# A change to a kernel

A Trainium2 kernel in Tile for eight cores. Each change is traced through the code before it is run; then its result is given, and at the end why.

## The inputs

From the reference program:

~~~python
kernel_name = 'mk_seq_preln_d1_jaxref_r8_ee266e'
~~~

The reference program's inputs, by name, type and shape, before any split over the cores:

~~~text
L0_attn_x: bfloat16 [16, 256, 256]
L0_attn_w_q_down: bfloat16 [192, 256]
L0_attn_q_norm_w: bfloat16 [192]
L0_attn_w_q_nope: bfloat16 [2048, 192]
L0_attn_w_q_rope: bfloat16 [1024, 192]
L0_attn_w_kv_down: bfloat16 [64, 256]
L0_attn_kv_norm_w: bfloat16 [64]
L0_attn_w_k_nope: bfloat16 [2048, 64]
L0_attn_w_v_up: bfloat16 [2048, 64]
L0_attn_w_k_rope: bfloat16 [64, 256]
L0_attn_w_o: bfloat16 [256, 2048]
L0_ffn_up_kernel: bfloat16 [256, 1024]
L0_ffn_up_bias: bfloat16 [1024]
L0_ffn_down_kernel: bfloat16 [1024, 256]
L0_ffn_down_bias: bfloat16 [256]
~~~

## The kernel

This version passes the check below. Lines that stand in the diff are not repeated here, as marked.

~~~python
import numpy as np
import ml_dtypes
import concourse.bass as bass
import concourse.tile as tile
from concourse import mybir
from concourse.kernels.custom_comms.mesh import tile_mesh_allgather_device
ALL = ("core_a", "core_b", "hbm")
GROUPS = [list(range(8))]
F32 = mybir.dt.float32
BF = mybir.dt.bfloat16
I32 = mybir.dt.int32
U16 = mybir.dt.uint16
AF = mybir.ActivationFunctionType
OP = mybir.AluOpType
AX = mybir.AxisListType
SHIFT = 55.0
SCALE = 192.0 ** -0.5
def input_shard_spec():
    return {
        "L0_attn_x": (ALL, None, None),
        "L0_attn_w_v_up": (ALL, None),
        "L0_attn_w_o": (None, ALL),
        "L0_ffn_up_kernel": (None, ALL),
        "L0_ffn_down_kernel": (ALL, None),
    }
def _tables():
    inv = 1.0 / 10000.0 ** (np.arange(0, 64, 2, dtype=np.float32) / 64.0)
    fr = np.arange(256, dtype=np.float32)[:, None] * inv[None, :]
    cos, sin = np.cos(fr), np.sin(fr)
# ... lines 30 to 44 stand in the diff
        tc.psum_pool(name="ps_s", bufs=2) as ps_s,
        tc.psum_pool(name="ps_o", bufs=2) as ps_o,
        tc.psum_pool(name="ps_m", bufs=2) as ps_m,
# ... lines 48 to 214 stand in the diff
        scl = C([128, 16], F32, "scl")
# ... lines 216 to 242 stand in the diff
            wt_[:].rearrange("p a b -> p (a b)").bitcast(U16),
            0x8000,
            g4[:].rearrange("p a b -> p (a b)").bitcast(U16),
# ... lines 246 to 352 stand in the diff
                pu = psm([128, 2, 256], F32, "pu")
                for i in range(2):
# ... lines 355 to 367 stand in the diff
            eng = nc.sync if r % 2 else nc.scalar
            eng.dma_start(
                out=out[2 * r:2 * r + 2, :, :].rearrange("b (s p) h -> p (b s) h", p=128),
                in_=yall[:, r, :].rearrange("p (t h) -> p t h", t=4),
            )
~~~

## The check

Each version is built for the chip and then run in the instruction-level simulator with its race detector on. The run must end, and the outputs must be finite and agree with the reference within bounds. A version can fail by a data race, a semaphore race, a deadlock, NaN or inf, wrong values, a read of memory that it has not written, or a refusal by the build. The simulator fills memory that was never written with NaN and refuses most reads of bytes that still belong to an earlier tile. Tile gives a tile its slot at its first write; tiles of one tag take their slots in the order in which the code first writes them, while other ready work may be reordered; a deadlock over slots is found when the kernel is built. The race detector takes semaphore waits and drains, with what follows from them, as order. Queue order serves between TensorE's matmuls and transposes, except in the row-tile case below; on another engine it does not order a compute instruction's write after an earlier compute instruction's read, whatever the distance. It also counts as data races, when nothing orders them, two engines on one PSUM bank and 32-partition quadrant, reads included; two matmuls from different row tiles of one tiling mode into one bank and quadrant; and two Pool instructions in which different Q7 cores both read or both write the same 16 partitions, the cores being counted from each operand's start partition. A wait on an engine's compute instruction covers its earlier compute instructions. Most reads of SBUF or PSUM bytes last written under another tensor's name are refused, padding included.

## Change 1, to the kernel above

~~~diff
--- before.py
+++ after.py
@@ -30,15 +30,16 @@
     q = np.stack([np.tile(cos.T, (4, 1)), np.tile(sin.T, (4, 1))], axis=1)
     k = np.stack([cos.reshape(2, 128, 32), sin.reshape(2, 128, 32)], axis=0)
     k = k.transpose(2, 1, 0, 3)
-    return q.astype(ml_dtypes.bfloat16), np.ascontiguousarray(k).astype(np.float32)
+    k = np.ascontiguousarray(k).astype(np.float32).reshape(128, 128)
+    first = np.concatenate([np.eye(128).astype(ml_dtypes.bfloat16), k.view(ml_dtypes.bfloat16)], axis=1)
+    return np.ascontiguousarray(first), q.astype(ml_dtypes.bfloat16)
 def kernel(tc, ins, outs):
     nc = tc.nc
     out = outs[0]
     x = ins["L0_attn_x"]
-    qtab_np, ktab_np = _tables()
+    cst_np, qtab_np = _tables()
+    cst_d = nc.inline_tensor(cst_np, name="cst")
     qtab_d = nc.inline_tensor(qtab_np, name="qtab")
-    ktab_d = nc.inline_tensor(ktab_np, name="ktab")
-    ident_d = nc.inline_tensor(np.eye(128).astype(ml_dtypes.bfloat16), name="ident")
     with (
         tc.sbuf_pool(name="const", bufs=1) as cp,
         tc.sbuf_pool(name="work", bufs=2) as wk,
@@ -48,167 +49,228 @@
     ):
         def C(shape, dt, name):
             return cp.tile(shape, dt, name=name)
-        ident = C([128, 128], BF, "ident")
+        def psm(shape, dt, name):
+            return ps_m.tile(shape, dt, name=name, tag="m")
+        cst = C([128, 384], BF, "cst")
+        ident = cst[:, 0:128]
+        ktab = cst[:, 128:384].bitcast(F32).rearrange("p (t c d) -> p t c d", t=2, c=2)
         x_sb = C([128, 4, 256], BF, "x_sb")
-        nat0 = C([128, 256], BF, "nat0")
-        nat1 = C([64, 256], BF, "nat1")
-        nat2 = C([128, 256], BF, "nat2")
-        wq = C([128, 16, 192], BF, "wq")
-        wk_ = C([128, 16, 64], BF, "wk_")
+        natq = C([96, 2, 256], BF, "natq")
+        natk = C([128, 256], BF, "natk")
+        wq = C([128, 8, 2, 192], BF, "wq")
+        wk_ = C([128, 8, 2, 64], BF, "wk_")
         wr = C([128, 8, 192], BF, "wr")
         qtab = C([128, 2, 256], BF, "qtab_sb")
-        ktab = C([128, 2, 2, 32], F32, "ktab_sb")
-        vecs = C([12, 128], BF, "vecs")
+        nw = C([128, 256], BF, "nw")
+        upb = C([8, 128], BF, "upb")
         upw = C([128, 2, 128], BF, "upw")
         dnw = C([128, 256], BF, "dnw")
         wv = C([128, 2, 64], BF, "wv")
         wo = C([128, 2, 256], BF, "wo")
         dbias = C([128, 256], BF, "dbias")
+        def row(name, n):
+            return ins[name][:].rearrange("(a b) -> a b", a=1).broadcast_to([128, n])
         xr = x[:, :, :].rearrange("b (s p) h -> p (b s) h", p=128)
         nc.sync.dma_start(out=x_sb[:, 0:2, :], in_=xr[:, 0:2, :])
-        nc.scalar.dma_start(out=ident[:], in_=ident_d[:, :])
-        nc.sync.dma_start(out=nat0[:], in_=ins["L0_attn_w_q_down"][0:128, :])
-        nc.scalar.dma_start(out=nat1[:], in_=ins["L0_attn_w_q_down"][128:192, :])
-        nc.sync.dma_start(out=nat2[0:64, :], in_=ins["L0_attn_w_kv_down"][:, :])
-        nc.scalar.dma_start(out=nat2[64:128, :], in_=ins["L0_attn_w_k_rope"][:, :])
+        nc.scalar.dma_start(out=cst[:], in_=cst_d[:, :])
+        nc.sync.dma_start(out=natq[:], in_=ins["L0_attn_w_q_down"][:, :].rearrange("(a p) h -> p a h", p=96))
+        nc.sync.dma_start(out=natk[0:64, :], in_=ins["L0_attn_w_kv_down"][:, :])
+        nc.sync.dma_start(out=natk[64:128, :], in_=ins["L0_attn_w_k_rope"][:, :])
         nc.sync.dma_start(out=x_sb[:, 2:4, :], in_=xr[:, 2:4, :])
-        nc.gpsimd.dma_start(out=wq[:], in_=ins["L0_attn_w_q_nope"][:, :].rearrange("(h d) q -> d h q", d=128))
-        nc.scalar.dma_start(out=wk_[:], in_=ins["L0_attn_w_k_nope"][:, :].rearrange("(h d) q -> d h q", d=128))
-        nc.sync.dma_start(out=wr[:], in_=ins["L0_attn_w_q_rope"][:, :].rearrange("(j r) q -> r j q", r=128))
-        nc.scalar.dma_start(out=ktab[:], in_=ktab_d[:, :, :, :])
-        nc.scalar.dma_start(out=qtab[:], in_=qtab_d[:, :, :])
-        nc.gpsimd.memset(vecs[:], 0.0)
-        qn, kvn = ins["L0_attn_q_norm_w"], ins["L0_attn_kv_norm_w"]
-        nc.sync.dma_start(out=vecs[0:8, :], in_=ins["L0_ffn_up_bias"][:].rearrange("(a b) -> a b", a=8))
-        nc.sync.dma_start(out=vecs[8:9, :], in_=qn[0:128].rearrange("(a b) -> a b", a=1))
-        nc.sync.dma_start(out=vecs[9:10, 0:64], in_=qn[128:192].rearrange("(a b) -> a b", a=1))
-        nc.sync.dma_start(out=vecs[10:11, 0:64], in_=kvn[:].rearrange("(a b) -> a b", a=1))
-        nc.sync.dma_start(out=vecs[10:11, 64:128], in_=kvn[:].rearrange("(a b) -> a b", a=1))
-        nc.gpsimd.dma_start(out=upw[:], in_=ins["L0_ffn_up_kernel"][:, :].rearrange("(k p) f -> p k f", p=128))
-        nc.gpsimd.dma_start(out=dnw[:], in_=ins["L0_ffn_down_kernel"][:, :])
-        nc.gpsimd.dma_start(out=wv[:], in_=ins["L0_attn_w_v_up"][:, :].rearrange("(h v) l -> v h l", v=128))
-        nc.gpsimd.dma_start(out=wo[:], in_=ins["L0_attn_w_o"][:, :].rearrange("(k p) v -> p k v", p=128))
-        nc.gpsimd.dma_start(
-            out=dbias[:],
-            in_=ins["L0_ffn_down_bias"][:].rearrange("(a b) -> a b", a=1).broadcast_to([128, 256]),
-        )
+        nc.sync.dma_start(out=wr[:], in_=ins["L0_attn_w_q_rope"][:, :].rearrange("(r j) q -> r j q", j=8))
+        nc.sync.dma_start(out=nw[:, 0:192], in_=row("L0_attn_q_norm_w", 192))
+        nc.sync.dma_start(out=nw[:, 192:256], in_=row("L0_attn_kv_norm_w", 64))
+        nc.sync.dma_start(out=wq[:], in_=ins["L0_attn_w_q_nope"][:, :].rearrange("(h p e) q -> p h e q", p=128, e=2))
+        nc.sync.dma_start(out=wk_[:], in_=ins["L0_attn_w_k_nope"][:, :].rearrange("(h p e) q -> p h e q", p=128, e=2))
+        nc.sync.dma_start(out=qtab[:], in_=qtab_d[:, :, :])
+        nc.sync.dma_start(out=upw[:], in_=ins["L0_ffn_up_kernel"][:, :].rearrange("(k p) f -> p k f", p=128))
+        nc.sync.dma_start(out=dnw[:], in_=ins["L0_ffn_down_kernel"][:, :])
+        nc.sync.dma_start(out=wo[:], in_=ins["L0_attn_w_o"][:, :].rearrange("(k p) v -> p k v", p=128))
+        nc.sync.dma_start(out=wv[:], in_=ins["L0_attn_w_v_up"][:, :].rearrange("(h v) l -> v h l", v=128))
+        nc.sync.dma_start(out=upb[:], in_=ins["L0_ffn_up_bias"][:].rearrange("(a b) -> a b", a=8))
+        nc.sync.dma_start(out=dbias[:], in_=row("L0_ffn_down_bias", 256))
         nshift = C([128, 1], F32, "nshift")
         nc.vector.memset(nshift[:], -SHIFT)
-        eps5 = C([128, 1], F32, "eps5")
-        nc.vector.memset(eps5[:], 1e-5)
-        eps6 = C([128, 1], F32, "eps6")
-        nc.vector.memset(eps6[:], 1e-6)
         nhalf = C([128, 4], F32, "nhalf")
-        nc.vector.memset(nhalf[:], -0.5)
-        def psm(shape, dt, name):
-            return ps_m.tile(shape, dt, name=name, tag="m")
-        vps = psm([128, 12], BF, "vps")
-        nc.tensor.transpose(vps[:], vecs[:], ident[0:12, 0:12])
-        vcol = C([128, 12], F32, "vcol")
-        nc.vector.tensor_copy(vcol[:], vps[:])
-        kscale = C([128, 1], F32, "kscale")
-        nc.vector.memset(kscale[:], 1.0)
-        nc.vector.tensor_copy(kscale[64:128, :], vcol[64:128, 10:11])
-        wT = C([128, 2, 320], BF, "wT")
-        for kk in range(2):
-            p = psm([128, 320], BF, "wTp")
-            cs = slice(kk * 128, kk * 128 + 128)
-            nc.tensor.transpose(p[:, 0:128], nat0[:, cs], ident[:])
-            nc.tensor.transpose(p[:, 128:192], nat1[:, cs], ident[0:64, 0:64])
-            nc.tensor.transpose(p[:, 192:320], nat2[:, cs], ident[:])
-            nc.scalar.copy(wT[:, kk, :], p[:])
-        def ln_rows(src, dst_bf, eps_t, idx, use_pool):
-            st = wk.tile([128, 6], F32, name="st")
-            mv = wk.tile([128, 2], F32, name="mv")
-            rs = wk.tile([128, 1], F32, name="rs")
-            nc.vector.bn_stats(st[:], src)
-            nc.vector.bn_aggr(mv[:], st[:])
-            if use_pool:
-                t = wk.tile([128, 1], F32, name="lt")
-                nc.vector.tensor_scalar(t[:], mv[:, 1:2], 1e-5, None, op0=OP.add)
-                nc.gpsimd.tensor_tensor(rs[:], t[:], nhalf[:, 0:1], op=OP.pow)
-            else:
-                t = wk.tile([128, 1], F32, name="lt")
-                nc.scalar.activation(t[:], mv[:, 1:2], AF.Ln, bias=eps_t[:], scale=1.0)
-                nc.scalar.activation(rs[:], t[:], AF.Exp, scale=-0.5)
-            nc.vector.tensor_scalar(dst_bf, src, mv[:, 0:1], rs[:], op0=OP.subtract, op1=OP.mult)
+        nc.gpsimd.memset(nhalf[:], -0.5)
+        kt_tok = C([128, 4, 129], BF, "kt_tok")
+        nc.gpsimd.memset(kt_tok[:, :, 128:129], 1.0)
+        def rsqrt_cols(dst, src, n, eps):
+            nc.gpsimd.tensor_scalar(dst, src, eps, None, op0=OP.add)
+            nc.gpsimd.tensor_tensor(dst, dst, nhalf[:, 0:n], op=OP.pow)
+        st = C([128, 4, 6], F32, "st")
+        mv = C([128, 4, 2], F32, "mv")
+        rs1 = C([128, 4], F32, "rs1")
+        xn = C([128, 4, 256], BF, "xn")
         xnT = C([128, 2, 512], BF, "xnT")
         cqT0 = C([128, 512], BF, "cqT0")
         cqT1 = C([64, 512], BF, "cqT1")
         Kp = C([128, 512], BF, "Kp")
-        kt_tok = C([128, 4, 129], BF, "kt_tok")
-        nc.vector.memset(kt_tok[:, :, 128:129], 1.0)
-        for t in range(4):
-            ts = slice(t * 128, t * 128 + 128)
-            xn = wk.tile([128, 256], BF, name="xn")
-            ln_rows(x_sb[:, t, :], xn[:], eps5, t, False)
-            p = psm([128, 2, 128], BF, "xnTp")
-            for kk in range(2):
-                nc.tensor.transpose(p[:, kk, :], xn[:, kk * 128:kk * 128 + 128], ident[:])
-            nc.vector.tensor_copy(xnT[:, :, ts], p[:])
-            pr = psm([128, 320], F32, "pr")
-            for kk in range(2):
-                nc.tensor.matmul(pr[:], lhsT=xnT[:, kk, ts], rhs=wT[:, kk, :], start=(kk == 0), stop=(kk == 1))
-            ss = wk.tile([128, 2], F32, name="ss")
-            sl = wk.tile([128, 2], F32, name="sl")
-            rr = wk.tile([128, 2], F32, name="rr")
-            junk = wk.tile([128, 192], BF, name="junk")
-            nc.scalar.activation(junk[:], pr[:, 0:192], AF.Square, scale=192.0 ** -0.5, accum_out=ss[:, 0:1])
-            nc.scalar.activation(junk[:, 0:64], pr[:, 192:256], AF.Square, scale=0.125, accum_out=ss[:, 1:2])
-            nc.scalar.activation(sl[:], ss[:], AF.Ln, bias=eps6[:], scale=1.0)
-            nc.scalar.activation(rr[:], sl[:], AF.Exp, scale=-0.5)
-            cq = wk.tile([128, 192], BF, name="cq")
-            nc.vector.tensor_scalar(cq[:], pr[:, 0:192], rr[:, 0:1], None, op0=OP.mult)
-            nc.vector.tensor_scalar(kt_tok[:, t, 64:128], pr[:, 192:256], rr[:, 1:2], None, op0=OP.mult)
-            m1 = wk.tile([128, 2, 32], F32, name="m1")
-            m2 = wk.tile([128, 2, 32], F32, name="m2")
-            prk = pr[:, 256:320].rearrange("p (a d) -> p a d", a=2)
-            cosb = ktab[:, t % 2, 0:1, :].broadcast_to([128, 2, 32])
-            sinb = ktab[:, t % 2, 1:2, :].broadcast_to([128, 2, 32])
-            nc.vector.tensor_tensor(m1[:], prk, cosb, op=OP.mult)
-            nc.vector.tensor_tensor(m2[:], prk, sinb, op=OP.mult)
-            nc.vector.tensor_tensor(kt_tok[:, t, 0:32], m1[:, 0, :], m2[:, 1, :], op=OP.subtract)
-            nc.vector.tensor_tensor(kt_tok[:, t, 32:64], m1[:, 1, :], m2[:, 0, :], op=OP.add)
-            p2 = psm([128, 3, 128], BF, "p2")
-            nc.tensor.transpose(p2[:, 0, :], cq[:, 0:128], ident[:])
-            nc.tensor.transpose(p2[0:64, 1, :], cq[:, 128:192], ident[:])
-            nc.tensor.transpose(p2[:, 2, :], kt_tok[:, t, 0:128], ident[:])
-            nc.vector.tensor_copy(cqT0[:, ts], p2[:, 0, :])
-            nc.vector.tensor_copy(cqT1[:, ts], p2[0:64, 1, :])
-            nc.vector.tensor_scalar(Kp[:, ts], p2[:, 2, :], kscale[:], None, op0=OP.mult)
+        ss = C([128, 4, 2], F32, "ss")
+        rr = C([128, 4, 2], F32, "rr")
+        wT = C([128, 2, 320], BF, "wT")
+        junk = C([128, 192], BF, "junk")
+        def ln1(b):
+            for t in (2 * b, 2 * b + 1):
+                nc.vector.bn_stats(st[:, t, :], x_sb[:, t, :])
+                nc.vector.bn_aggr(mv[:, t, :], st[:, t, :])
+            rsqrt_cols(rs1[:, 2 * b:2 * b + 2], mv[:, 2 * b:2 * b + 2, 1], 2, 1e-5)
+            for t in (2 * b, 2 * b + 1):
+                nc.vector.tensor_scalar(xn[:, t, :], x_sb[:, t, :], mv[:, t, 0:1], rs1[:, t:t + 1], op0=OP.subtract, op1=OP.mult)
+        ln1(0)
+        for kk in range(2):
+            p = psm([128, 320], BF, "wTp")
+            cs = slice(kk * 128, kk * 128 + 128)
+            for a in range(2):
+                nc.tensor.transpose(p[:, a * 96:a * 96 + 96], natq[:, a, cs], ident[0:96, 0:96])
+            nc.tensor.transpose(p[:, 192:320], natk[:, cs], ident)
+            nc.scalar.copy(wT[:, kk, :], p[:])
+        ln1(1)
+        R0 = C([128, 2, 16, 4, 8], BF, "R0")
+        R1 = C([64, 2, 16, 4, 8], BF, "R1")
+        def rope_weights():
+            pb = ps_s.tile([128, 2, 8, 128], BF, name="pb", tag="s")
+            for j in range(8):
+                nc.tensor.transpose(pb[:, 0, j, :], wr[:, j, 0:128], ident)
+            for j in range(8):
+                nc.tensor.transpose(pb[0:64, 1, j, :], wr[:, j, 128:192], ident)
+            s0 = pb[:, 0, :, :].rearrange("p j (h a d) -> p a h d j", h=16, a=2)
+            s1 = pb[0:64, 1, :, :].rearrange("p j (h a d) -> p a h d j", h=16, a=2)
+            nc.scalar.copy(R0[:, 0], s0[:, 0])
+            nc.scalar.copy(R0[:, 1], s0[:, 1])
+            nc.scalar.copy(R1[:, 0], s1[:, 0])
+            nc.vector.tensor_copy(R1[:, 1], s1[:, 1])
+        def proj(b):
+            bs = slice(b * 256, b * 256 + 256)
+            T = (2 * b, 2 * b + 1)
+            p = psm([128, 2, 256], BF, "xnTp")
+            for i, t in enumerate(T):
+                for kk in range(2):
+                    nc.tensor.transpose(p[:, kk, i * 128:i * 128 + 128], xn[:, t, kk * 128:kk * 128 + 128], ident)
+            nc.scalar.copy(xnT[:, :, bs], p[:])
+            pr = ps_s.tile([128, 2, 512], F32, name="pr", tag="s")
+            for i, t in enumerate(T):
+                for kk in range(2):
+                    nc.tensor.matmul(pr[:, i, 0:320], lhsT=xnT[:, kk, t * 128:t * 128 + 128], rhs=wT[:, kk, :], start=(kk == 0), stop=(kk == 1))
+            for i, t in enumerate(T):
+                nc.scalar.activation(junk[:, 0:192], pr[:, i, 0:192], AF.Square, scale=192.0 ** -0.5, accum_out=ss[:, t, 0:1])
+                nc.scalar.activation(junk[:, 0:64], pr[:, i, 192:256], AF.Square, scale=0.125, accum_out=ss[:, t, 1:2])
+            s2 = ss[:, 2 * b:2 * b + 2, :].rearrange("p t c -> p (t c)")
+            r2 = rr[:, 2 * b:2 * b + 2, :].rearrange("p t c -> p (t c)")
+            rsqrt_cols(r2, s2, 4, 1e-6)
+            m1 = wk.tile([128, 2, 2, 32], F32, name="m1")
+            m2 = wk.tile([128, 2, 2, 32], F32, name="m2")
+            for i in range(2):
+                prk = pr[:, i, 256:320].rearrange("p (a d) -> p a d", a=2)
+                cosb = ktab[:, i, 0:1, :].broadcast_to([128, 2, 32])
+                sinb = ktab[:, i, 1:2, :].broadcast_to([128, 2, 32])
+                nc.vector.tensor_tensor(m1[:, i], prk, cosb, op=OP.mult)
+                nc.vector.tensor_tensor(m2[:, i], prk, sinb, op=OP.mult)
+            kk_ = kt_tok[:, 2 * b:2 * b + 2, :]
+            nc.gpsimd.tensor_tensor(kk_[:, :, 0:32], m1[:, :, 0, :], m2[:, :, 1, :], op=OP.subtract)
+            nc.gpsimd.tensor_tensor(kk_[:, :, 32:64], m1[:, :, 1, :], m2[:, :, 0, :], op=OP.add)
+            p2 = psm([128, 3, 256], BF, "p2")
+            for i, t in enumerate(T):
+                cq = wk.tile([128, 192], BF, name="cq")
+                nc.vector.scalar_tensor_tensor(cq[:], pr[:, i, 0:192], rr[:, t, 0:1], nw[:, 0:192], op0=OP.mult, op1=OP.mult)
+                nc.vector.scalar_tensor_tensor(kt_tok[:, t, 64:128], pr[:, i, 192:256], rr[:, t, 1:2], nw[:, 192:256], op0=OP.mult, op1=OP.mult)
+                ts = slice(i * 128, i * 128 + 128)
+                nc.tensor.transpose(p2[:, 0, ts], cq[:, 0:128], ident)
+                nc.tensor.transpose(p2[0:64, 1, ts], cq[:, 128:192], ident)
+                nc.tensor.transpose(p2[:, 2, ts], kt_tok[:, t, 0:128], ident)
+            nc.vector.tensor_copy(cqT0[:, bs], p2[:, 0, :])
+            nc.scalar.copy(cqT1[:, bs], p2[0:64, 1, :])
+            nc.scalar.copy(Kp[:, bs], p2[:, 2, :])
         M0 = C([128, 1024], BF, "M0")
         M1 = C([64, 1024], BF, "M1")
-        for hh in range(2):
+        def absorbed_weights(hh):
             pa = ps_s.tile([128, 2, 512], F32, name="pa", tag="s")
             for h in range(8):
                 H = hh * 8 + h
-                nc.tensor.matmul(pa[:, 0, h * 64:h * 64 + 64], lhsT=wq[:, H, 0:128], rhs=wk_[:, H, :], start=True, stop=True)
-                nc.tensor.matmul(pa[0:64, 1, h * 64:h * 64 + 64], lhsT=wq[:, H, 128:192], rhs=wk_[:, H, :], start=True, stop=True)
-            nc.scalar.activation(M0[:, hh * 512:hh * 512 + 512], pa[:, 0, :], AF.Copy, scale=vcol[:, 8:9])
-            nc.scalar.activation(M1[:, hh * 512:hh * 512 + 512], pa[0:64, 1, :], AF.Copy, scale=vcol[0:64, 9:10])
-        R0 = C([128, 2, 16, 32], BF, "R0")
-        R1 = C([64, 2, 16, 32], BF, "R1")
-        for jj in range(2):
-            pb = ps_s.tile([128, 2, 4, 128], BF, name="pb", tag="s")
-            for j in range(4):
-                J = jj * 4 + j
-                nc.tensor.transpose(pb[:, 0, j, :], wr[:, J, 0:128], ident[:])
-                nc.tensor.transpose(pb[0:64, 1, j, :], wr[:, J, 128:192], ident[:])
-            s0 = pb[:, 0, :, :].rearrange("p j (h a d) -> p (j h) a d", h=2, a=2)
-            s1 = pb[0:64, 1, :, :].rearrange("p j (h a d) -> p (j h) a d", h=2, a=2)
+                ps = slice(64 * (H % 2), 64 * (H % 2) + 64)
+                for e in range(2):
+                    nc.tensor.matmul(pa[:, 0, h * 64:h * 64 + 64], lhsT=wq[ps, H // 2, e, 0:128], rhs=wk_[ps, H // 2, e, :], start=(e == 0), stop=(e == 1))
+                for e in range(2):
+                    nc.tensor.matmul(pa[0:64, 1, h * 64:h * 64 + 64], lhsT=wq[ps, H // 2, e, 128:192], rhs=wk_[ps, H // 2, e, :], start=(e == 0), stop=(e == 1))
+            nc.scalar.copy(M0[:, hh * 512:hh * 512 + 512], pa[:, 0, :])
+            nc.vector.tensor_copy(M1[:, hh * 512:hh * 512 + 512], pa[0:64, 1, :])
+        Qps, abs_, t1s, t3s = [], [], [], []
+        for b in range(2):
+            Qps.append(C([128, 16, 256], BF, f"Qp{b}"))
+            abs_.append(C([128, 2, 4, 256], BF, f"ab{b}"))
+            t1s.append(C([128, 4, 256], BF, f"t1{b}"))
+            t3s.append(C([128, 4, 256], BF, f"t3{b}"))
+        def rope_mm(b, g):
+            bs = slice(b * 256, b * 256 + 256)
+            pr2 = psm([128, 2, 256], F32, "pr2")
             for a in range(2):
-                nc.vector.tensor_scalar(R0[:, a, jj * 8:jj * 8 + 8, :], s0[:, :, a, :], vcol[:, 8:9], None, op0=OP.mult)
-                nc.vector.tensor_scalar(R1[:, a, jj * 8:jj * 8 + 8, :], s1[:, :, a, :], vcol[0:64, 9:10], None, op0=OP.mult)
+                l0 = R0[:, a, 4 * g:4 * g + 4].rearrange("p h d j -> p (h d j)")
+                l1 = R1[:, a, 4 * g:4 * g + 4].rearrange("p h d j -> p (h d j)")
+                nc.tensor.matmul(pr2[:, a, :], lhsT=l0, rhs=cqT0[:, bs], start=True, stop=False)
+                nc.tensor.matmul(pr2[:, a, :], lhsT=l1, rhs=cqT1[:, bs], start=False, stop=True)
+            nc.scalar.copy(abs_[b][:, :, g, :], pr2[:])
+        def rope_rot(b, g2):
+            gs = slice(2 * g2, 2 * g2 + 2)
+            A, B = abs_[b][:, 0, gs, :], abs_[b][:, 1, gs, :]
+            t1, t3 = t1s[b], t3s[b]
+            cosb = qtab[:, 0:1, :].broadcast_to([128, 2, 256])
+            sinb = qtab[:, 1:2, :].broadcast_to([128, 2, 256])
+            t2 = wk.tile([128, 2, 256], BF, name="t2")
+            t4 = wk.tile([128, 2, 256], BF, name="t4")
+            nc.vector.tensor_tensor(t1[:, gs], A, cosb, op=OP.mult)
+            nc.vector.tensor_tensor(t2[:], B, sinb, op=OP.mult)
+            nc.vector.tensor_tensor(t1[:, gs], t1[:, gs], t2[:], op=OP.subtract)
+            nc.vector.tensor_tensor(t3[:, gs], B, cosb, op=OP.mult)
+            nc.vector.tensor_tensor(t4[:], A, sinb, op=OP.mult)
+            nc.vector.tensor_tensor(t3[:, gs], t3[:, gs], t4[:], op=OP.add)
+            Qv = Qps[b][:].rearrange("p (g h) q -> p g h q", h=4)
+            for h4 in range(4):
+                ps = slice(32 * h4, 32 * h4 + 32)
+                nc.sync.dma_start(out=Qv[0:32, gs, h4, :], in_=t1[ps, gs, :])
+                nc.sync.dma_start(out=Qv[32:64, gs, h4, :], in_=t3[ps, gs, :])
+        def latent(b, jj):
+            bs = slice(b * 256, b * 256 + 256)
+            Q2 = Qps[b][:].rearrange("p (j e) q -> p j e q", e=2)
+            pl = psm([128, 2, 256], F32, "pl")
+            for j in range(2):
+                J = jj * 2 + j
+                nc.tensor.matmul(pl[:, j, :], lhsT=M0[:, J * 128:J * 128 + 128], rhs=cqT0[:, bs], start=True, stop=False)
+                nc.tensor.matmul(pl[:, j, :], lhsT=M1[:, J * 128:J * 128 + 128], rhs=cqT1[:, bs], start=False, stop=True)
+            nc.scalar.copy(Q2[64:128, 2 * jj:2 * jj + 2, 0, :], pl[0:64, :, :])
+            nc.vector.tensor_copy(Q2[64:128, 2 * jj:2 * jj + 2, 1, :], pl[64:128, :, :])
+        proj(0)
+        rope_weights()
+        for g in range(2):
+            rope_mm(0, g)
+        rope_rot(0, 0)
+        for g in range(2, 4):
+            rope_mm(0, g)
+        rope_rot(0, 1)
+        for hh in range(2):
+            absorbed_weights(hh)
+        for jj in range(4):
+            latent(0, jj)
+        proj(1)
+        vps = psm([128, 8], BF, "vps")
+        nc.tensor.transpose(vps[:], upb[:], ident[0:8, 0:8])
+        vcol = C([128, 8], F32, "vcol")
+        nc.vector.tensor_copy(vcol[:], vps[:])
         pack = C([128, 768], BF, "pack")
         pall = C([128, 8, 768], BF, "pall")
         pq = psm([128, 4, 128], BF, "pq")
         for kk in range(2):
-            nc.tensor.transpose(pq[:, kk, :], upw[:, kk, :], ident[:])
-            nc.tensor.transpose(pq[:, 2 + kk, :], dnw[:, kk * 128:kk * 128 + 128], ident[:])
+            nc.tensor.transpose(pq[:, kk, :], upw[:, kk, :], ident)
+            nc.tensor.transpose(pq[:, 2 + kk, :], dnw[:, kk * 128:kk * 128 + 128], ident)
         wt_ = C([128, 16, 32], BF, "wt_")
-        nc.vector.tensor_copy(wt_[:].rearrange("p a b -> p (a b)"), pq[:].rearrange("p a b -> p (a b)"))
+        nc.scalar.copy(wt_[:].rearrange("p a b -> p (a b)"), pq[:].rearrange("p a b -> p (a b)"))
+        qa = C([128, 16, 32], BF, "qa")
+        wa = C([128, 16, 32], BF, "wa")
+        nc.vector.tensor_scalar(
+            wa[:].rearrange("p a b -> p (a b)").bitcast(U16), wt_[:].rearrange("p a b -> p (a b)").bitcast(U16),
+            0x7FFF, None, op0=OP.bitwise_and,
+        )
         amax = C([128, 16], F32, "amax")
-        nc.vector.tensor_reduce(amax[:], wt_[:], axis=AX.X, op=OP.max, apply_absolute_value=True)
+        nc.vector.tensor_reduce(amax[:], wa[:], axis=AX.X, op=OP.max)
         nc.vector.tensor_scalar(amax[:], amax[:], 1e-30, None, op0=OP.max)
         p2e = C([128, 16], F32, "p2e")
         nc.vector.tensor_scalar(p2e[:].bitcast(I32), amax[:].bitcast(I32), 0x7F800000, None, op0=OP.bitwise_and)
@@ -216,27 +278,19 @@
         nc.vector.tensor_scalar(scl[:], p2e[:], 0.25, None, op0=OP.mult)
         isc = C([128, 16], F32, "isc")
         nc.vector.reciprocal(isc[:], scl[:])
-        qa = C([128, 16, 32], BF, "qa")
-        wa = C([128, 16, 32], BF, "wa")
-        nc.vector.tensor_scalar(
-            wa[:].rearrange("p a b -> p (a b)").bitcast(U16), wt_[:].rearrange("p a b -> p (a b)").bitcast(U16),
-            0x7FFF, None, op0=OP.bitwise_and,
-        )
-        nc.vector.tensor_tensor(qa[:], wa[:], isc[:].unsqueeze(2).broadcast_to([128, 16, 32]), op=OP.mult)
+        QE = nc.gpsimd
+        QE.tensor_tensor(qa[:], wa[:], isc[:].unsqueeze(2).broadcast_to([128, 16, 32]), op=OP.mult)
         qf = qa[:].rearrange("p a b -> p (a b)")
         g1 = C([128, 512], BF, "g1")
-        g2 = C([128, 512], BF, "g2")
+        g2_ = C([128, 512], BF, "g2")
         g3 = C([128, 512], BF, "g3")
-        nc.vector.tensor_scalar(g1[:], qf, 0.25, None, op0=OP.is_ge)
-        for m in (0.75, 1.25, 1.75):
-            nc.vector.scalar_tensor_tensor(g1[:], qf, m, g1[:], op0=OP.is_ge, op1=OP.add)
-        nc.vector.tensor_scalar(g2[:], qf, 2.5, None, op0=OP.is_ge)
-        nc.vector.scalar_tensor_tensor(g2[:], qf, 3.5, g2[:], op0=OP.is_ge, op1=OP.add)
-        nc.vector.tensor_scalar(g3[:], qf, 5.0, 2.0, op0=OP.is_ge, op1=OP.mult)
-        nc.vector.tensor_tensor(g2[:], g2[:], g3[:], op=OP.add)
-        nc.vector.scalar_tensor_tensor(g1[:], g1[:], 0.5, g2[:], op0=OP.mult, op1=OP.add)
+        nc.vector.tensor_scalar(g1[:], qf, 0.25, 0.5, op0=OP.is_ge, op1=OP.mult)
+        for m, s in ((0.75, 0.5), (1.25, 0.5), (1.75, 0.5), (2.5, 1.0), (3.5, 1.0), (5.0, 2.0)):
+            gg = wk.tile([128, 512], BF, name="gg")
+            nc.vector.tensor_scalar(gg[:], qf, m, s, op0=OP.is_ge, op1=OP.mult)
+            QE.tensor_tensor(g1[:], g1[:], gg[:], op=OP.add)
         g4 = C([128, 16, 32], BF, "g4")
-        nc.vector.tensor_tensor(g4[:], g1[:].rearrange("p (a b) -> p a b", a=16), scl[:].unsqueeze(2).broadcast_to([128, 16, 32]), op=OP.mult)
+        QE.tensor_tensor(g4[:], g1[:].rearrange("p (a b) -> p a b", a=16), scl[:].unsqueeze(2).broadcast_to([128, 16, 32]), op=OP.mult)
         g5 = C([128, 4, 128], BF, "g5")
         nc.vector.scalar_tensor_tensor(
             g5[:].rearrange("p a b -> p (a b)").bitcast(U16),
@@ -246,107 +300,80 @@
             op0=OP.bitwise_and,
             op1=OP.bitwise_or,
         )
-        pz = psm([128, 4, 128], BF, "pz")
-        for kk in range(4):
-            nc.tensor.transpose(pz[:, kk, :], g5[:, kk, :], ident[:])
-        nc.vector.tensor_copy(pack[:, 0:512], pz[:].rearrange("p a b -> p (a b)"))
         pw = psm([128, 2, 256], BF, "pw")
         for h in range(2):
             for kk in range(2):
-                nc.tensor.transpose(pw[:, h, kk * 128:kk * 128 + 128], wo[:, kk, h * 128:h * 128 + 128], ident[:])
+                nc.tensor.transpose(pw[:, h, kk * 128:kk * 128 + 128], wo[:, kk, h * 128:h * 128 + 128], ident)
         woT = C([128, 2, 256], BF, "woT")
         nc.vector.tensor_copy(woT[:], pw[:])
         pn = psm([128, 256], F32, "pn")
         nc.tensor.matmul(pn[0:64, :], lhsT=wv[:, 0, :], rhs=woT[:, 0, :], start=True, stop=True)
         nc.tensor.matmul(pn[64:128, :], lhsT=wv[:, 1, :], rhs=woT[:, 1, :], start=True, stop=True)
-        nc.vector.tensor_scalar(pack[:, 512:768], pn[:], vcol[:, 10:11], None, op0=OP.mult)
+        nc.vector.tensor_copy(pack[:, 512:768], pn[:])
+        pz = psm([128, 4, 128], BF, "pz")
+        for kk in range(4):
+            nc.tensor.transpose(pz[:, kk, :], g5[:, kk, :], ident)
+        nc.vector.tensor_copy(pack[:, 0:512], pz[:].rearrange("p a b -> p (a b)"))
         tile_mesh_allgather_device(tc, pall[:], pack[:], "R p f -> S p R f", replica_groups=GROUPS)
         rl = C([128, 2, 4, 2, 4], F32, "rl")
         x2 = C([128, 4, 256], F32, "x2")
+        xn2 = C([128, 4, 256], BF, "xn2")
         xn2T = C([128, 2, 512], BF, "xn2T")
         y = C([128, 4, 256], BF, "y")
-        for b in range(2):
-            bs = slice(b * 256, b * 256 + 256)
-            Qp = wk.tile([128, 16, 256], BF, name="Qp")
-            ab = wk.tile([128, 2, 4, 256], BF, name="ab")
-            for g in range(4):
-                pr2 = psm([128, 2, 256], F32, "pr2")
-                for a in range(2):
-                    l0 = R0[:, a, 4 * g:4 * g + 4, :].rearrange("p h d -> p (h d)")
-                    l1 = R1[:, a, 4 * g:4 * g + 4, :].rearrange("p h d -> p (h d)")
-                    nc.tensor.matmul(pr2[:, a, :], lhsT=l0, rhs=cqT0[:, bs], start=True, stop=False)
-                    nc.tensor.matmul(pr2[:, a, :], lhsT=l1, rhs=cqT1[:, bs], start=False, stop=True)
-                nc.scalar.copy(ab[:, :, g, :], pr2[:])
-            cosb = qtab[:, 0:1, :].broadcast_to([128, 4, 256])
-            sinb = qtab[:, 1:2, :].broadcast_to([128, 4, 256])
-            t1 = wk.tile([128, 4, 256], BF, name="t1")
-            t2 = wk.tile([128, 4, 256], BF, name="t2")
-            t3 = wk.tile([128, 4, 256], BF, name="t3")
-            t4 = wk.tile([128, 4, 256], BF, name="t4")
-            nc.vector.tensor_tensor(t1[:], ab[:, 0, :, :], cosb, op=OP.mult)
-            nc.vector.tensor_tensor(t2[:], ab[:, 1, :, :], sinb, op=OP.mult)
-            nc.vector.tensor_tensor(t1[:], t1[:], t2[:], op=OP.subtract)
-            nc.vector.tensor_tensor(t3[:], ab[:, 1, :, :], cosb, op=OP.mult)
-            nc.vector.tensor_tensor(t4[:], ab[:, 0, :, :], sinb, op=OP.mult)
-            nc.vector.tensor_tensor(t3[:], t3[:], t4[:], op=OP.add)
-            Qv = Qp[:].rearrange("p (g h) q -> p g h q", h=4)
-            for h4 in range(4):
-                ps = slice(32 * h4, 32 * h4 + 32)
-                nc.sync.dma_start(out=Qv[0:32, :, h4, :], in_=t1[ps, :, :])
-                nc.sync.dma_start(out=Qv[32:64, :, h4, :], in_=t3[ps, :, :])
-            Q2 = Qp[:].rearrange("p (j e) q -> p j e q", e=2)
-            for jj in range(4):
-                pl = psm([128, 2, 256], F32, "pl")
-                for j in range(2):
-                    J = jj * 2 + j
-                    nc.tensor.matmul(pl[:, j, :], lhsT=M0[:, J * 128:J * 128 + 128], rhs=cqT0[:, bs], start=True, stop=False)
-                    nc.tensor.matmul(pl[:, j, :], lhsT=M1[:, J * 128:J * 128 + 128], rhs=cqT1[:, bs], start=False, stop=True)
-                nc.scalar.copy(Q2[64:128, 2 * jj:2 * jj + 2, 0, :], pl[0:64, :, :])
-                nc.vector.tensor_copy(Q2[64:128, 2 * jj:2 * jj + 2, 1, :], pl[64:128, :, :])
-            OT = wk.tile([128, 8, 256], BF, name="OT")
-            for g in range(4):
-                P = wk.tile([128, 2, 4, 256], BF, name="P", bufs=3)
-                for kt in range(2):
-                    sc = ps_s.tile([128, 4, 256], F32, name="sc", tag="s")
-                    for i in range(2):
+        last_exp = [None]
+        def attend(b, g, OT):
+            Qp = Qps[b]
+            P = wk.tile([128, 2, 4, 256], BF, name="P", bufs=3)
+            for kt in range(2):
+                sc = ps_s.tile([128, 4, 256], F32, name="sc", tag="s")
+                for i in range(2):
+                    nc.tensor.matmul(
+                        sc[:, 2 * i:2 * i + 2, :].rearrange("p a q -> p (a q)"),
+                        lhsT=Kp[:, b * 256 + kt * 128:b * 256 + kt * 128 + 128],
+                        rhs=Qp[:, 4 * g + 2 * i:4 * g + 2 * i + 2, :].rearrange("p a q -> p (a q)"),
+                        start=True, stop=True,
+                    )
+                last_exp[0] = nc.scalar.activation(P[:, kt, :, :], sc[:], AF.Exp, bias=nshift[:], scale=SCALE)
+            On = wk.tile([128, 2, 4, 64], BF, name="On")
+            for qt in range(2):
+                o = ps_o.tile([128, 4, 65], F32, name="o", tag="o")
+                for h in range(4):
+                    for kt in range(2):
                         nc.tensor.matmul(
-                            sc[:, 2 * i:2 * i + 2, :].rearrange("p a q -> p (a q)"),
-                            lhsT=Kp[:, b * 256 + kt * 128:b * 256 + kt * 128 + 128],
-                            rhs=Qp[:, 4 * g + 2 * i:4 * g + 2 * i + 2, :].rearrange("p a q -> p (a q)"),
-                            start=True, stop=True,
+                            o[:, h, :], lhsT=P[:, kt, h, qt * 128:qt * 128 + 128],
+                            rhs=kt_tok[:, 2 * b + kt, 64:129], start=(kt == 0), stop=(kt == 1),
                         )
-                    nc.scalar.activation(P[:, kt, :, :], sc[:], AF.Exp, bias=nshift[:], scale=SCALE)
-                On = wk.tile([128, 2, 4, 64], BF, name="On")
+                r = rl[:, b, g, qt, :]
+                nc.vector.reciprocal(r, o[:, :, 64])
+                nc.vector.tensor_tensor(On[:, qt, :, :], o[:, :, 0:64], r.unsqueeze(2).broadcast_to([128, 4, 64]), op=OP.mult)
+            pt = psm([128, 2, 2, 128], BF, "pt")
+            for j in range(2):
                 for qt in range(2):
-                    o = ps_o.tile([128, 4, 65], F32, name="o")
-                    for h in range(4):
-                        for kt in range(2):
-                            nc.tensor.matmul(
-                                o[:, h, :], lhsT=P[:, kt, h, qt * 128:qt * 128 + 128],
-                                rhs=kt_tok[:, 2 * b + kt, 64:129], start=(kt == 0), stop=(kt == 1),
-                            )
-                    r = rl[:, b, g, qt, :]
-                    nc.vector.reciprocal(r, o[:, :, 64])
-                    nc.vector.tensor_tensor(On[:, qt, :, :], o[:, :, 0:64], r.unsqueeze(2).broadcast_to([128, 4, 64]), op=OP.mult)
-                pt = psm([128, 2, 2, 128], BF, "pt")
-                for j in range(2):
-                    for qt in range(2):
-                        nc.tensor.transpose(pt[:, j, qt, :], On[:, qt, 2 * j:2 * j + 2, :].rearrange("p h l -> p (h l)"), ident[:])
-                nc.vector.tensor_copy(OT[:, 2 * g:2 * g + 2, :], pt[:].rearrange("p j a q -> p j (a q)"))
+                    nc.tensor.transpose(pt[:, j, qt, :], On[:, qt, 2 * j:2 * j + 2, :].rearrange("p h l -> p (h l)"), ident)
+            nc.vector.tensor_copy(OT[:, 2 * g:2 * g + 2, :], pt[:].rearrange("p j a q -> p j (a q)"))
+        st2 = C([128, 4, 6], F32, "st2")
+        mv2 = C([128, 4, 2], F32, "mv2")
+        rs2 = C([128, 4], F32, "rs2")
+        def oproj(b, OT):
+            T = (2 * b, 2 * b + 1)
+            po = psm([128, 2, 256], F32, "po")
             for qt in range(2):
-                t = 2 * b + qt
-                po = psm([128, 256], F32, "po")
                 for j in range(8):
-                    nc.tensor.matmul(po[:], lhsT=OT[:, j, qt * 128:qt * 128 + 128], rhs=pall[:, j, 512:768], start=(j == 0), stop=(j == 7))
-                nc.vector.tensor_tensor(x2[:, t, :], po[:], x_sb[:, t, :], op=OP.add)
-                xn = wk.tile([128, 256], BF, name="xn2")
-                ln_rows(x2[:, t, :], xn[:], eps5, t, True)
-                p = psm([128, 2, 128], BF, "xnTp2")
+                    nc.tensor.matmul(po[:, qt, :], lhsT=OT[:, j, qt * 128:qt * 128 + 128], rhs=pall[:, j, 512:768], start=(j == 0), stop=(j == 7))
+            for qt, t in enumerate(T):
+                nc.vector.tensor_tensor(x2[:, t, :], po[:, qt, :], x_sb[:, t, :], op=OP.add)
+                nc.vector.bn_stats(st2[:, t, :], x2[:, t, :])
+                nc.vector.bn_aggr(mv2[:, t, :], st2[:, t, :])
+            rsqrt_cols(rs2[:, 2 * b:2 * b + 2], mv2[:, 2 * b:2 * b + 2, 1], 2, 1e-5)
+            p = psm([128, 2, 256], BF, "xnTp2")
+            for qt, t in enumerate(T):
+                nc.vector.tensor_scalar(xn2[:, t, :], x2[:, t, :], mv2[:, t, 0:1], rs2[:, t:t + 1], op0=OP.subtract, op1=OP.mult)
                 for kk in range(2):
-                    nc.tensor.transpose(p[:, kk, :], xn[:, kk * 128:kk * 128 + 128], ident[:])
-                nc.vector.tensor_copy(xn2T[:, :, t * 128:t * 128 + 128], p[:])
+                    nc.tensor.transpose(p[:, kk, qt * 128:qt * 128 + 128], xn2[:, t, kk * 128:kk * 128 + 128], ident)
+            nc.vector.tensor_copy(xn2T[:, :, b * 256:b * 256 + 256], p[:])
+            for t in T:
                 nc.gpsimd.tensor_tensor(x2[:, t, :], x2[:, t, :], dbias[:], op=OP.add)
-        for b in range(2):
+        def ffn(b):
             bs = slice(b * 256, b * 256 + 256)
             hT = wk.tile([128, 8, 256], BF, name="hT")
             for f2 in range(4):
@@ -355,13 +382,31 @@
                     f = 2 * f2 + i
                     for kk in range(2):
                         nc.tensor.matmul(pu[:, i, :], lhsT=pall[:, f, kk * 128:kk * 128 + 128], rhs=xn2T[:, kk, bs], start=(kk == 0), stop=(kk == 1))
-                    nc.scalar.activation(hT[:, f, :], pu[:, i, :], AF.Gelu_apprx_tanh, bias=vcol[:, f:f + 1], scale=1.0)
+                with tc.issue_after(last_exp[0].ins):
+                    for i in range(2):
+                        f = 2 * f2 + i
+                        nc.scalar.activation(hT[:, f, :], pu[:, i, :], AF.Gelu_apprx_tanh, bias=vcol[:, f:f + 1], scale=1.0)
             for qt in range(2):
                 t = 2 * b + qt
                 pd = ps_o.tile([128, 256], F32, name="pd", tag="o")
                 for f in range(8):
                     nc.tensor.matmul(pd[:], lhsT=hT[:, f, qt * 128:qt * 128 + 128], rhs=pall[:, f, 256:512], start=(f == 0), stop=(f == 7))
                 nc.vector.tensor_tensor(y[:, t, :], pd[:], x2[:, t, :], op=OP.add)
+        OT0 = C([128, 8, 256], BF, "OT0")
+        OT1 = C([128, 8, 256], BF, "OT1")
+        for g in range(4):
+            attend(0, g, OT0)
+            rope_mm(1, g)
+            if g % 2:
+                rope_rot(1, g // 2)
+            latent(1, g)
+        for g in range(4):
+            attend(1, g, OT1)
+            if g == 1:
+                oproj(0, OT0)
+        ffn(0)
+        oproj(1, OT1)
+        ffn(1)
         yall = C([128, 8, 1024], BF, "yall")
         tile_mesh_allgather_device(tc, yall[:], y[:].rearrange("p t h -> p (t h)"), "R p f -> S p R f", replica_groups=GROUPS)
         for r in range(8):
~~~

### Trace

1. The diff, hunk by hunk.
 - Tables: identity and k table become one bf16 array `cst` [128, 384].
 - Loads: `natq` [96,2,256], `natk`, `wq` [128,8,2,192], `wk_` [128,8,2,64], `wr` split "(r j)", `nw` replacing the norm columns, `upb` [8,128]. Most loads move to `nc.sync`.
 - Norms: `rsqrt_cols` on Pool, with batched `st`, `mv`, `ss`, `rr`.
 - `rope_weights`: one `pb` of tag "s".
 - `proj`: `pr` moves to tag "s"; `xnTp` and `p2` stay on tag "m".
 - `absorbed_weights`: `pa` of tag "s", contraction over 64 partitions in two steps.
 - `rope_mm`, `rope_rot`, `latent`: become functions, interleaved with attention.
 - Quantisation: partly on Pool; `pz` moves after `pn`.
 - `attend`, `oproj`, `ffn`: reordered; Gelu placed under `tc.issue_after`.

2. `cst`: do both views read written bytes? The host array is 128 identity columns plus k, 128 fp32 per row viewed as 256 bf16, which gives 384. One DMA writes all of `cst`. `ident` is columns 0:128. `ktab` starts at byte 256, a multiple of 4, and bitcasts to 128 fp32 = 2·2·32. Name and extent match, so this closes.

3. Weight transposes: `natq` row a·96+p goes to `p[:, a*96:a*96+96]`, so a=0 fills 0..95 and a=1 fills 96..191; `natk` fills 192..319. All 320 columns that `nc.scalar.copy(wT[:, kk, :], p[:])` reads are written. Every operand starts at partition 0. Closed.

4. Pool norms: is each operand legal? `mv`, `ss`, `rr`, `rs1` and `nhalf` are all SBUF, and `pr` is read only by Scalar and Vector, so Pool touches no PSUM. The in-place `pow` reads and writes the same partitions per core. For b=0, `rsqrt_cols(r2, s2, 4, 1e-6)` covers tiles 0 and 1 by two columns, and all four `accum_out` columns were written just before. Closed.

5. PSUM space: `ps_s` holds 4096 B tiles: `pr` 2·512·4, `pb` 2·8·128·2, `pa` 2·512·4, `sc` 4·256·4. Two buffers make 4 banks. `ps_o` has 2 and `ps_m` 2, total 8. `p2` is 3·256·2 = 1536 B and `pr2` 2048 B, one bank each. It fits exactly.

6. Rope weights: row index is r·8+j, and within a head (h·64 + a·32 + d) r = h·8 + a·4 + d', with d = d'·8 + j. The view "p j (h a d) -> p a h d j" with h=16, a=2 leaves d=4, and R0 is [128,2,16,4,8]. Flattening (h d j) for four heads gives 128 columns in head, then d order. `qtab` is tiled four times by 32, which agrees.

7. Norm weights: `kscale` on K and `vcol[:, 10:11]` on `pn` vanish; `kt_tok[:, t, 64:128]` is now multiplied by `nw[:, 192:256]`, and serves both K and V. The q weight is multiplied into `cq` instead of M and R. The values agree.

8. `absorbed_weights`: the load "(h p e) q -> p h e q" with p=128, e=2 puts source row h·256 + 2p + e on partition p. Head H holds rows H·128..H·128+127, so head 0 lies on partitions 0..63 and head 1 on 64..127 of h=0. The code follows that: `ps = slice(64 * (H % 2), 64 * (H % 2) + 64)`. The arithmetic is right: 64 partitions times two values of e cover 128.
 Which tile of the PE array does each matmul take? H=0 has K=64 starting at partition 0; H=1 has K=64 starting at partition 64. The Trainium skill's TensorE page says the row tile follows where `lhsT` and `rhs` start, so these are row tiles 0 and 64 of a 64-row mode. Formerly K was 128 from partition 0, one row tile only.
 Where do they write? H=0 writes `pa[:, 0, 0:64]`, H=1 writes `pa[:, 0, 64:128]`, H=7 writes `pa[:, 0, 448:512]`. `pa[:, 0, :]` is 512 fp32 = 2048 B, one whole bank, across all four quadrants. Thus H=0 and H=1 share bank and quadrants with different row tiles and the same M=128 mode. The second pair does the same in `pa[0:64, 1, ...]` with M=64, on quadrants 0 and 1.

9. Is anything ordering H=0 before H=1? Between them in the queue stand only H=0's two bank-1 matmuls. All belong to TensorE, with no other engine's result consumed between; the only operands are `wq` and `wk_`, each loaded by one DMA before. No semaphore wait arises from the data flow. Tile gives two TensorE instructions queue order only, which does not serve across row tiles, as the check says. The Trainium skill's PSUM page states that two TensorE writes from different row tiles of one tiling mode into one bank and quadrant raise the collision, or give silently wrong sums at narrow widths. Disjoint columns do not help, since the hazard is by bank. The pattern repeats within each `hh` call, for H=1/H=2 up to H=6/H=7 and for H=8/H=9 up to H=14/H=15, on every schedule that keeps the printed matmul order.

10. Could `latent` or `proj` show the same? `latent` mixes K=128 with K=64, both from partition 0: different modes, row start 0. `pn` uses column tiles with K=128. Transposes of `upb` (8 rows) and `natq` (96 rows) each start at 0. None adds another pair of row tiles.

11. Slot order: tag "s" goes `pr`, `pb`, `pa`, `pa`, `pr`, then `sc`; each tile's readers come from work already written in code order. In `proj`, `xnTp` is copied out before `p2` is needed. `last_exp[0]` at `ffn(0)` is the Exp of b=1, g=3, and ffn's tiles follow attend's. No cycle shows.

12. Quantisation: `gg` has two buffers with Vector writes and Pool adds to `g1`; all SBUF. Thresholds sum 0.5·4 + 1 + 1 + 2 = 6 as before. `pack` is filled in both halves before the gather. Closed.

13. Weighing: the one fault met is the row-tile pair in `absorbed_weights`, built into the layout and not dependent on timing, since no wait separates H even from H odd. The forecast is a data race reported on bank 0 of `pa`.

Verdict before the run: it fails with a data race (chance of passing: 7 in 100).

### Result

The version produced NaN or inf.

~~~text
concourse.bass_interp.WorkerFailure: Worker process crashed during simulation: 1 (exit code 1), 2 (exit code 1), 3 (exit code 1), 4 (exit code 1), 5 (exit code 1), 6 (exit code 1), 7 (exit code 1), 8 (exit code 1)
Worker 1 raised bass_rust.NonfiniteError: cst has 184 nan elements, 0.37434895833333337%
(The other workers' errors are in this exception's `raised`, and on stderr.)
~~~

## Trying a fix

All 8 workers fail. Worker 1 finds 184 NaN elements in `cst`: 184 of 128·384 = 49152 is the printed 0.374%. `_tables` splits every fp32 of `k` by `k.view(ml_dtypes.bfloat16)`; a low half is arbitrary mantissa bits, and one with exponent field 0xFF and a nonzero fraction reads as bf16 NaN. The loaded bytes are right, but the change gave them a floating type. The repair keeps one array and one DMA as uint16, which has no NaN, and views `ident` as bf16 and `ktab` as fp32. No other printed table mixes types. Step 9's collision is not in this message but would follow it, so even heads now fill bank 0 of `pa` and odd heads bank 1: M0 part in columns 0:256, M1 part in 256:512.

~~~diff
--- before.py
+++ after.py
@@ -33,5 +33,5 @@
     k = np.ascontiguousarray(k).astype(np.float32).reshape(128, 128)
     first = np.concatenate([np.eye(128).astype(ml_dtypes.bfloat16), k.view(ml_dtypes.bfloat16)], axis=1)
-    return np.ascontiguousarray(first), q.astype(ml_dtypes.bfloat16)
+    return np.ascontiguousarray(first).view(np.uint16), q.astype(ml_dtypes.bfloat16)
 def kernel(tc, ins, outs):
     nc = tc.nc
@@ -52,6 +52,6 @@
         def psm(shape, dt, name):
             return ps_m.tile(shape, dt, name=name, tag="m")
-        cst = C([128, 384], BF, "cst")
-        ident = cst[:, 0:128]
+        cst = C([128, 384], U16, "cst")
+        ident = cst[:, 0:128].bitcast(BF)
         ktab = cst[:, 128:384].bitcast(F32).rearrange("p (t c d) -> p t c d", t=2, c=2)
         x_sb = C([128, 4, 256], BF, "x_sb")
@@ -190,9 +190,11 @@
                 ps = slice(64 * (H % 2), 64 * (H % 2) + 64)
                 for e in range(2):
-                    nc.tensor.matmul(pa[:, 0, h * 64:h * 64 + 64], lhsT=wq[ps, H // 2, e, 0:128], rhs=wk_[ps, H // 2, e, :], start=(e == 0), stop=(e == 1))
+                    nc.tensor.matmul(pa[:, h % 2, (h // 2) * 64:(h // 2) * 64 + 64], lhsT=wq[ps, H // 2, e, 0:128], rhs=wk_[ps, H // 2, e, :], start=(e == 0), stop=(e == 1))
                 for e in range(2):
-                    nc.tensor.matmul(pa[0:64, 1, h * 64:h * 64 + 64], lhsT=wq[ps, H // 2, e, 128:192], rhs=wk_[ps, H // 2, e, :], start=(e == 0), stop=(e == 1))
-            nc.scalar.copy(M0[:, hh * 512:hh * 512 + 512], pa[:, 0, :])
-            nc.vector.tensor_copy(M1[:, hh * 512:hh * 512 + 512], pa[0:64, 1, :])
+                    nc.tensor.matmul(pa[0:64, h % 2, 256 + (h // 2) * 64:256 + (h // 2) * 64 + 64], lhsT=wq[ps, H // 2, e, 128:192], rhs=wk_[ps, H // 2, e, :], start=(e == 0), stop=(e == 1))
+            d0 = M0[:, hh * 512:hh * 512 + 512].rearrange("p (i r c) -> p r i c", r=2, c=64)
+            d1 = M1[:, hh * 512:hh * 512 + 512].rearrange("p (i r c) -> p r i c", r=2, c=64)
+            nc.scalar.copy(d0, pa[:, :, 0:256].rearrange("p r (i c) -> p r i c", c=64))
+            nc.vector.tensor_copy(d1, pa[0:64, :, 256:512].rearrange("p r (i c) -> p r i c", c=64))
         Qps, abs_, t1s, t3s = [], [], [], []
         for b in range(2):
~~~

An integer table has no NaN, and its views give the same bf16 and fp32 values. Each `pa` bank then sees one row tile; 4·64 + 4·64 = 512 columns fill it exactly, and PSUM stays at 8 banks. Scalar and Vector now both read both banks, a pair that Tile serialises. Remaining risks are a refusal of the uint16 inline table or of a view, and a fault in the long rest of the change that the first stop hid. Chance of passing: 72 in 100.

The patched version passed the check.

The run confirms that the check accepts the retyped table and the new bank layout together; neither hunk was run alone, nor the patched version on a chip. The uint16 hunk moves the same bytes, so it only quiets the check. The bank hunk removes the row-tile pair, but "would follow it" is unproven: no run reported that collision. It gives up the separate banks of the Scalar and Vector copies out of `pa`, which Tile now serialises.

## Why change 1 failed

The message's percentage fits the 49152 bf16 elements of `cst`: what a `dma_start` reads is tested for finiteness in the dtype of the view through which it is read, and the load reads `cst_d[:, :]` as bf16. It was the DRAM tensor named `cst` that was tested. In the earlier kernel `ktab` was loaded from a separate fp32 table, `ktab_d`, and read as F32, which protected it.

On a chip the copied bytes reach `ktab` as the right fp32 values, so for the reported failure only the checker objects.

The trace in hindsight. Step 2 went wrong in its close. It checked bytes, alignment and names of `cst`, ended "Name and extent match, so this closes", and never asked which values those bytes form as bf16. The printed `k.view(ml_dtypes.bfloat16)` and the load's `in_=cst_d[:, :]`, a bf16 read with no bitcast, show it: the 16384 lower halves are mantissa bits that nothing keeps from being NaN as bf16.

Step 13 therefore weighed only the row-tile pair, and the verdict of a data race is not what was reported.

No run tested the row-tile pair of steps 8 and 9, since the first run's message says nothing of a race and the patched version no longer has the pair. By the check's text and the Trainium skill's PSUM page the pair is a fault. The patched version gives each row tile its own bank of `pa`, and its copies put the heads back in their old order in `M0` and `M1`.

To carry over. When fp32 data is packed with bf16 data in one tensor, check what the bytes are in the dtype of every view through which an instruction or a DMA reads them: lower fp32 halves can be bf16 NaN, while pairs of bf16 identity elements are finite as fp32, and an integer dtype has no NaN at all.
